# A change to a kernel

A Trainium2 kernel in raw Bass. Each change is traced through the code before it is run; then its result is given, and at the end why.

## The inputs

From the reference program:

~~~python
kernel_name = 'mk_conv_seq_d4_conv_nchw512_r2_ba6bea'
~~~

The reference program's inputs, by name, type and shape:

~~~text
x: float32 [8, 256, 32, 32]
L0_conv_gn_w: float32 [256]
L0_conv_gn_b: float32 [256]
L0_conv_qkv_w: float32 [768, 256]
L0_conv_qkv_b: float32 [768]
L0_conv_proj_w: float32 [256, 256]
L0_conv_proj_b: float32 [256]
L1_conv_pre_g: float32 [256]
L1_conv_pre_b: float32 [256]
L1_conv_norm_g: float32 [256]
L1_conv_norm_b: float32 [256]
L1_conv_post_g: float32 [256]
L1_conv_post_b: float32 [256]
L1_conv_pos_emb: float32 [1, 256, 32, 32]
L1_conv_wq: float32 [256, 256]
L1_conv_wk: float32 [256, 256]
L1_conv_wv: float32 [256, 256]
L1_conv_wq0: float32 [128, 256]
L1_conv_wq1: float32 [128, 256]
L1_conv_wk0: float32 [128, 256]
L1_conv_wk1: float32 [128, 256]
L1_conv_wv0: float32 [128, 256]
L1_conv_wv1: float32 [128, 256]
L1_conv_sa_w1: float32 [32, 256, 1, 1]
L1_conv_sa_b1: float32 [32]
L1_conv_sa_w2: float32 [32, 32, 3, 3]
L1_conv_sa_b2: float32 [32]
L1_conv_sa_w3: float32 [1, 32, 1, 1]
L1_conv_sa_b3: float32 [1]
L1_conv_ff_w1: float32 [256, 512]
L1_conv_ff_b1: float32 [256]
L1_conv_ff_w2: float32 [256, 256]
L1_conv_ff_b2: float32 [256]
L1_conv_out_w: float32 [256, 256]
L1_conv_out_b: float32 [256]
L2_conv_gn_w: float32 [256]
L2_conv_gn_b: float32 [256]
L2_conv_qkv_w: float32 [768, 256]
L2_conv_qkv_b: float32 [768]
L2_conv_proj_w: float32 [256, 256]
L2_conv_proj_b: float32 [256]
L3_conv_gn_w: float32 [256]
L3_conv_gn_b: float32 [256]
L3_conv_qkv_w: float32 [768, 256]
L3_conv_qkv_b: float32 [768]
L3_conv_out_w: float32 [256, 256]
L3_conv_out_b: float32 [256]
~~~

## The kernel

This version passes the check below. Parts that the changes do not touch are left out, as marked.

~~~python
from contextlib import ExitStack
import numpy as np
import concourse.bass as bass
from concourse import mybir
F32 = mybir.dt.float32
F32R = mybir.dt.float32r
ALU = mybir.AluOpType
ACT = mybir.ActivationFunctionType
AX = mybir.AxisListType
P = 128
SAMPLES = 8
C = 256
CT = C // P
SIDE = 32
T = SIDE * SIDE
HALF = 512
NH = T // HALF
D = 32
GROUP = 4
# ... lines 20 to 25 left out
BANKS = 8
ADDED = 6
RESIDENT = [("sa1", 192), ("sa2", 96), ("sa3", 128), ("ident", P), ("gmean", P)]
# ... lines 29 to 38 left out
def places(pack):
    at, c = {}, 0
    for n, width in pack:
        at[n] = (c, width)
        c += width
    return at, c
AT, COLS = places(RESIDENT)
STREAM_AT, STREAM_COLS = places(STREAM)
FOLD_AT, FOLD_COLS = places(FOLD)
EPS = {"0": 1e-5, "pre": 1e-6, "norm": 1e-6, "post": 1e-6, "2": 1e-5, "3": 1e-5}
class Attention:
    def __init__(self, kind, turn, sample):
        self.kind, self.turn, self.sample = kind, turn, sample
        self.wide = kind in "m3"
        self.ctiles = 2 if kind == "3" else 1
        self.steps = 2 if kind == "3" else 4
        self.per = 8 if self.wide else 32
        self.units = self.steps * self.per
# ... lines 57 to 63 stand in the diff
        return 0 if self.kind == "3" else s // NH
    def buf(self, s):
        return (self.ring + s) % Q_RING
class Between:
    def __init__(self, kind, turn, sample):
        self.kind, self.turn, self.sample = kind, turn, sample
QUARTERS = [(t, nh) for nh in range(NH) for t in range(CT)]
def tile(name, i, parts, at, step=1.0, out=1.5):
    return [(at + k * step, name, (i, k)) for k in range(parts)] + [(at + (parts - 1) * step + out, name + " out", i)]
def each(name, items, at, step=1.0):
    return [(at + k * step, name, i) for k, i in enumerate(items)]
def norm(name, at, lag, src, dst, one=1):
    return [(at, "aggr", name), (at + lag, "mean", name), (at + lag + one, "mean out", name),
# ... lines 77 to 82 stand in the diff
        out += tile(o, i, 2, at + 2 * n * step, step, 1.3 * step)
    return out
def group(g):
    return [(o, (g, nh)) for o in "kq" for nh in range(NH)]
def values(at, step):
    out = []
    for t in range(4):
        out += tile("v", t, 2, at + 2 * t * step, step, 1.3 * step)
    return out
def proj(kind):
    out = []
    for nh, at in ((0, 1), (1, 13)):
        for m in range(CT):
            out += tile("proj", (kind, nh, m), 2, at + m, 2, 1.5)
            out.append((at + m + 4.5 + m, "stats", ({"1": "e", "3": "m"}[kind], m, nh)))
    return out
WMAX = [(0, p) for p in range(QT * NH)]
def quads(pairs, at, step, apart):
    out = []
    for n, (s, quad) in enumerate(pairs):
        out.append((at + n * step, "quad", (s, quad)))
        out += [(at + n * step + j * apart, "max", (s, GROUP * quad + j)) for j in range(GROUP)]
    return out
def stacks(at, step):
    return each("stack", [(k, j) for k in ("k", 0, 1) for j in range(GROUP)], at, step)
def narrow_start(first, cols, early, step):
    return quads([(0, n) for n in range(QUADS)], first, step, step / GROUP) + [(cols, "cols", 0)] + \
        quads([(1, n) for n in range(EARLY_QUADS)], early, step, min(0.45, step / GROUP))
def stages(kind):
    if kind == "0":
        out = each("stats", [("f",) + q for q in QUARTERS], 0.5, 0.5) + norm("0", 2.6, 1.3, "f", "x", 0.4) + \
            projections(group(0), 9.5, 0.45) + stacks(12.2, 1.1) + values(13.5, 0.6) + \
# ... lines 115 to 123 stand in the diff
    elif kind == "m":
        out = projections(group(0)[2:] + group(1)[2:], 1, 0.4) + projections(group(0)[:2] + group(1)[:2], 4.4, 0.4) + \
            values(8, 0.4) + each("max", WMAX, 9.3, 0.4) + [(13.2, "cols", 0)]
# ... lines 127 to 133 stand in the diff
        out += norm("post", 36, 3, "o", "o") + each("res", QUARTERS, 46.5, 1) + \
            each("stats", [("x",) + q for q in QUARTERS], 51, 1) + norm("2", 55, 3, "x", "m") + \
            projections(group(0), 71.1, 1) + stacks(77.6, 2.5) + values(82.1, 2) + projections(group(1), 109.1, 1.7) + \
            narrow_start(86, 120.5, 118, 4)
    else:
        out = proj("3") + norm("3", 21, 3.5, "m", "x") + values(40.1, 1.6) + \
            projections(group(0)[2:] + group(1)[2:], 64.5, 2) + projections(group(0)[:2] + group(1)[:2], 97, 1.2) + \
            each("max", WMAX, 110, 1) + [(120, "cols", 0)]
    out.sort(key=lambda e: e[0])
    names = [name for _, name, _ in out]
    made = [k for k, n in enumerate(names) if n in "qk"]
    assert not made or max([k for k, n in enumerate(names) if n == "apply"] + [-1]) < made[0]
# ... lines 146 to 184 left out
def plan():
    behind = None
    for att, between in SLOTS:
        left = stages(between.kind) if between is not None else []
        if att is None:
# ... lines 190 to 192 left out
            for _, name, i in left:
                yield name, between, i
        else:
            for u in range(att.units):
# ... lines 197 to 200 left out
                while left and left[0][0] < u + 1:
                    _, name, i = left.pop(0)
                    yield name, between, i
            assert not left, (between.kind, left)
        behind = att
    if behind is not None:
# ... lines 207 to 213 stand in the diff
    elif _name in ("pos", "res"):
# ... lines 215 to 220 stand in the diff
    if not att.wide:
        for s in range(1, att.steps):
            n, r = divmod(u - first_quad(s), 4)
            if r == 0 and 0 <= n < QUADS and (s > 1 or n >= EARLY_QUADS):
                return s, n
    return None
# ... lines 227 to 254 left out
NAMES = "eaxomf"
def homes(turn):
    at = dict(zip(NAMES, (2, 3, 1, 4, 5, 0)))
    for _ in range(turn + 1):
        at = dict(zip(NAMES, (at["f"], at["x"], at["e"], at["a"], at["o"], at["m"])))
    return at
def build_program(nc, x, pos, resident, stream, fold, out):
    ctx = ExitStack()
    with ctx:
        base = [16512]
        def sb(name, shape, dt=F32, at=None):
            size = 4
            for n in shape[1:]:
                size *= n
            offset = base[0] if at is None else at
            if at is None:
                base[0] += -(-size // 32) * 32
                assert base[0] <= nc.sbuf_usable_end, (name, base[0])
            return nc.alloc_sbuf_tensor_at(name, list(shape), dt, offset=offset)
        W = sb("weights", [P, COLS])
        WS = sb("weight_stream", [P, 1536])
        FF = sb("ff2_ffo", [P, 512])
        WV3 = sb("wv3_wp3", [P, 512])
        BOUT = sb("folded_bias", [P, 4, CT])
# ... lines 279 to 284 stand in the diff
        QS = sb("q_stack", [P, Q_RING, GROUP, HALF], F32R)
        WLO = sb("wide_low", [P, CT, T], F32R)
        HIS = sb("high_parts", [P, 2, 2, T], F32R)
        pr_at = base[0]
        PR = sb("probs", [P, P_RING, 4, HALF])
        FOLDED = sb("fold_in", [P, FOLD_COLS], at=pr_at)
        STG = sb("low_parts", [P, 2, T], F32R)
        FULL = sb("full_parts", [P, 2, T], at=base[0] - 8 * T)
        ADD = sb("probs_added", [P, 4, HALF])
        AVS = sb("av_normed", [P, HALF])
        RT = sb("sums_turned", [P, HALF])
        NR = sb("neg_row", [P, 2, HALF], F32R)
        NT_ = sb("neg_max_t", [GROUP * QT, P], F32R)
        MC = sb("max_cols", [P, 2, NH, GROUP, QT])
        NM = sb("neg_max", [P, GROUP * QT])
        R = sb("recip", [P, HALF // D])
        ST = sb("stats", [P, CT, NH, 6])
        MV = sb("mean_var", [P, CT, 2])
        GM = sb("group_mean", [P, CT])
        DV = sb("deviation", [P, CT])
        SQ = sb("dev_squared", [P, CT])
        VE = sb("var_eps", [P, CT])
        RS = sb("rstd", [P, CT])
        GA = sb("gn_scale", [P, CT])
        GS = sb("gn_shift", [P, CT])
        PAUSE = sb("pause", [P, 1])
        PS = [ctx.enter_context(nc.psum_tensor(f"bank{i}", [P, HALF], F32)) for i in range(BANKS)]
        def sem(name):
            return ctx.enter_context(nc.semaphore(name))
        consts, loaded, fold_loaded = sem("consts"), sem("loaded"), sem("fold_loaded")
        x_loaded, pos_loaded, out_done = sem("x_loaded"), sem("pos_loaded"), sem("out_done")
        ws_loaded = sem("ws_loaded")
        full = [sem(f"full{i}") for i in range(BANKS)]
        read = [sem(f"read{i}") for i in range(BANKS)]
        p_used, p_added, out_ready = sem("p_used"), sem("p_added"), sem("out_ready")
        nm_ready, row_ready = sem("nm_ready"), sem("row_ready")
# ... lines 321 to 326 stand in the diff
        def stacks_done(att, s):
            return STACK[s] * (att.narrow0 + 1) + (16 * att.restored if s % NH == 0 else 0)
        def w(name, parts=P):
            a, n = AT[name]
            return W[0:parts, a:a + n]
        def wcol(name, i, parts=P, base=0):
            a, _ = AT[name]
            return W[base:base + parts, a + i:a + i + 1]
        def act_buf(turn, name):
            return BUF[homes(turn)[name]]
        EDGE = SIDE + 2
        def padded_image(turn):
            flat = act_buf(turn, "o")[0:3 * D, :, :].rearrange("p a b -> p (a b)")[:, 0:EDGE * EDGE]
            return flat.rearrange("p (r c) -> p r c", c=EDGE)
# ... lines 341 to 353 left out
        tiles = {}
        def until_full(eng, key):
            bank, _, n = tiles[key]
            eng.wait_ge(full[bank], n + 1)
            return PS[bank]
        def until_read(eng, key):
            bank, n, _ = tiles[key]
            eng.wait_ge(read[bank], n + 1)
        def reading(key):
            return read[tiles[key][0]]
        def filling(key):
            return full[tiles[key][0]]
        def half(nh):
            return slice(nh * HALF, (nh + 1) * HALF)
# ... lines 368 to 374 left out
        def _(pe):
            def mm(dst, lhsT, rhs, start, stop, **kw):
                return nc.tensor.matmul(dst, lhsT, rhs, start=start, stop=stop, **kw)
            count = {"ws": 0, "h": 0, "gn": 0, "turn": 0}
# ... lines 379 to 391 left out
            def give(key):
                count["turn"] += 1
                given[held.pop(key)] = count["turn"]
# ... lines 395 to 420 left out
            def sums(bank, probs, start, stop):
                for j in range(GROUP):
                    ins = mm(bank[D * j:D * j + D, :], ONES[:, 0:D], probs[:, j, :], start, stop,
# ... lines 424 to 427 left out
            def values_narrow(att, s, i):
# ... lines 429 to 433 left out
                for j in range(GROUP):
                    h = GROUP * att.head(s) + j
                    ins = mm(bank[D * j:D * j + D, :], VT[:, att.index % 2, i, D * h:D * h + D], probs[:, j, :],
                             i == 0, i == 7, tile_position=(0, D * j))
                if i < ADDED:
                    ins.then_inc(p_used, 1)
                if i == 7:
                    ins.then_inc(filling(key), 1)
            def sums_narrow(att, s, part):
                key = ("sums", att.index, s)
                if part < 2:
                    if part == 0:
                        take(key, True)
                    sums(PS[tiles[key][0]], narrow_probs(att, s, ADDED + part), part == 0, False).then_inc(p_used, 1)
                else:
                    pe.wait_ge(p_added, att.adds0 + att.adds * (s + 1))
                    sums(PS[tiles[key][0]], ADD, False, True).then_inc(filling(key), 1)
            def values_wide(att, s, kt):
# ... lines 452 to 454 left out
                for d, key in enumerate(keys):
# ... lines 456 to 458 left out
                    ins = mm(PS[tiles[key][0]][:, :], VT[:, att.index % 2, kt, col:col + P], probs, kt == 0, kt == 7)
                    if kt == 7 and d + 1 < att.ctiles:
                        ins.then_inc(filling(key), 1)
                if kt % 4 == 3:
                    ins.then_inc(p_used, 1)
# ... lines 464 to 468 left out
            def maximum(att, s, p):
# ... lines 470 to 480 left out
                for ct in range(att.ctiles):
                    g = att.head(s) + ct
                    ins = mm(bank[:, :], q[:, g, q0:q0 + P], k[:, g, half(kh)], ct == 0, ct == att.ctiles - 1)
                ins.then_inc(filling(key), 1)
            def quad(att, s, n):
# ... lines 486 to 493 left out
                for j, key in enumerate(keys):
                    r = slice(D * j, D * j + D)
                    mm(banks[j][:, :], HIS[r, g, 0, q0:q0 + P], HIS[r, g, 1, half(kh)], True, True,
                       tile_position=(D * j, 0)).then_inc(filling(key), 1)
# ... lines 498 to 534 left out
            def product(key, parts, part, dst, operands):
# ... lines 536 to 539 left out
                for k in range(part * n, (part + 1) * n):
                    lhsT, rhs, at = operands[k]
                    ins = mm(bank[dst, at], lhsT, rhs, k == 0 or operands[k - 1][2] != at,
                             k == len(operands) - 1 or operands[k + 1][2] != at)
                if part == parts - 1:
                    ins.then_inc(filling(key), 1)
# ... lines 546 to 550 left out
            pe.wait_ge(consts, CONSTS)
# ... lines 552 to 556 left out
            for i, (first, second) in enumerate((("ff2", "ffo"), ("wv3", "wp3"))):
                bank = take(("fold", i))
                for m in range(CT):
                    for k in range(CT):
                        ins = mm(bank[:, m * C:(m + 1) * C], folding(first)[:, k, m * P:(m + 1) * P],
                                 folding(second)[:, k, :], k == 0, k == CT - 1)
                ins.then_inc(filling(("fold", i)), 1)
            bank = take(("fold", 2))
            for i, (name, bias) in enumerate((("wp0", "bv0"), ("wp2", "bv2"), ("wp3", "bv3"), ("ffo", "bff2"))):
                for m in range(CT):
                    for k in range(CT):
                        c = CT * i + m
                        ins = mm(bank[:, c:c + 1], folding(name)[:, k, m * P:(m + 1) * P], wcol(bias, k), k == 0,
                                 k == CT - 1)
            ins.then_inc(filling(("fold", 2)), 1)
            for event, it, i in PLAN:
# ... lines 573 to 576 left out
                elif event == "mean":
# ... lines 578 to 580 left out
                    pe.wait_ge(gn_mean, count["gn"])
                    mm(bank[:, 0:CT], w("gmean"), MV[:, :, 0], True, True).then_inc(filling(key), 1)
                elif event == "var":
                    key = ("var", it.sample, i)
                    bank = take(key, True)
                    pe.wait_ge(gn_dev, count["gn"])
# ... lines 587 to 590 left out
                elif event == "proj":
                    (kind, nh, m), part = i
                    if i == ((kind, 0, 0), 0):
                        count["ws"] += 1
                        pe.wait_ge(ws_loaded, 16 * count["ws"])
                    if part == 0:
                        until_made(pe, it.after, nh)
                    product(("proj", it.sample, i[0]), 2, part, slice(0, P),
                            dense(stream_w(0), [act_buf(it.after.turn, it.after.dst)], m, nh))
                elif event == "sa1":
                    nh, part = i
                    pe.wait_ge(a_ready, RAISED[it.sample, "pos", (1, nh)])
                    w1 = w("sa1").rearrange("p (k n) -> p k n", k=CT)
                    product(("sa1", it.sample, nh), 2, part, slice(0, 3 * D),
                            [(w1[:, k, :], act_buf(it.turn, "a")[:, k, half(nh)], EVERY) for k in range(CT)])
# ... lines 606 to 612 stand in the diff
                            [(w2[:, dy, :], padded_image(it.turn)[:, dy + rows * nh:dy + rows * (nh + 1), 1:SIDE + 1],
# ... lines 614 to 620 stand in the diff
                    (nh, m), part = i
                    if i == ((0, 0), 0):
                        count["ws"] += 1
                        pe.wait_ge(ws_loaded, 16 * count["ws"])
                    if part == 0:
                        until_made(pe, it.after, nh)
                    product(("ff1", it.sample, i[0]), 4, part, slice(0, P),
                            dense(WS[:, 0:1024], [act_buf(it.turn, "o"), act_buf(it.turn, "m")], m, nh))
                elif event == "ffo":
                    (nh, m), part = i
                    if part == 0:
                        until_read(pe, ("ff1", it.sample, (nh, 1)))
                    product(("ffo", it.sample, i[0]), 2, part, slice(0, P),
                            dense(FF[:, :], [act_buf(it.turn, "f")], m, nh))
                elif event in ("q", "k"):
                    (g, nh), part = i
                    if event == ("q" if it.feeds.wide else "k") and i == ((0, 0), 0):
                        count["ws"] += 1
                        pe.wait_ge(ws_loaded, 16 * count["ws"])
                        pe.wait_ge(h_ready, count["h"])
                        if it.kind == "m":
                            pe.wait_ge(e_ready, COLOURED[it.sample, (1, 1)])
                    name = {"0": "x", "1": "o", "m": "f" if event == "q" else "o", "2": "m", "3": "x"}[it.kind]
                    wt = stream_w("qk".index(event)).rearrange("p (g k n) -> p g k n", g=2, k=CT)
                    product((event, it.feeds.index, i[0]), 2, part, slice(0, P),
                            [(wt[:, g, k, :], act_buf(it.turn, name)[:, k, half(nh)], EVERY) for k in range(CT)])
                elif event == "v":
                    four, part = i
                    if i == (0, 0):
                        pe.wait_ge(h_ready, count["h"])
                    src = act_buf(it.turn, {"0": "x", "1": "o", "m": "o", "2": "m", "3": "x"}[it.kind])
                    wt = (WV3[:, :] if it.kind == "3" else stream_w(2)).rearrange("p (k n) -> p k n", k=CT)
                    product(("v", it.feeds.index, four), 2, part, slice(0, P),
                            [(src[:, k, (2 * four + t) * P:(2 * four + t + 1) * P], wt[:, k, :],
# ... lines 655 to 662 stand in the diff
                    maximum(it.feeds, *i)
                elif event == "cols":
                    columns(it.feeds, i)
            assert not held
        @block.scalar
        def _(act):
            act.wait_ge(loaded, 16)
            count = {"coef": 0, "out": 0}
            def score(att, u):
# ... lines 672 to 679 left out
                bank = until_full(act, key)
                act.activation(PR[:, m % P_RING, j, :], bank[:, :], ACT.Exp, scale=att.scale).then_inc(reading(key), 1)
            for event, it, i in PLAN:
                if event == "score":
                    score(it, i)
                elif event == "apply":
                    name, src, dst, t, nh = i
                    if (t, nh) == (0, 0):
                        count["coef"] += 1
# ... lines 689 to 725 stand in the diff
                    bank = until_full(act, key)
                    act.activation(act_buf(it.turn, "o")[:, m, half(nh)], bank[:, :], ACT.Identity,
                                   bias=BOUT[:, 3, m:m + 1]).then_inc(reading(key), 1)
                elif event in ("q out", "k out"):
                    att = it.feeds
                    g, nh = i
                    name = event[0]
                    o, cols = "qk".index(name), half(nh)
                    key = (name, att.index, i)
                    bank = until_full(act, key)
                    bias = 0.0 if it.kind in "1m" else wcol(f"b{name}{it.kind}", g)
# ... lines 737 to 749 left out
                    act.activation(high, bank[:, :], ACT.Identity, bias=bias).then_inc(hi_done, 1)
                    act.activation(whole, bank[:, :], ACT.Identity, bias=bias).then_inc(reading(key), 1)
                elif event == "v out":
                    key = ("v", it.feeds.index, i)
                    bank = until_full(act, key)
                    act.activation(VT[:, it.feeds.index % 2, 2 * i:2 * i + 2, :].rearrange("p a b -> p (a b)"),
                                   bank[:, :], ACT.Identity).then_inc(reading(key), 1)
        @block.vector
        def _(dve):
            dve.wait_ge(loaded, 16)
            count = {"vec": 0, "gn": 0, "h": 0, "x": 0, "rstd": 0}
            own = {}
            def mark(name, ins):
                ins.then_inc(vec, 1)
                count["vec"] += 1
                own[name] = count["vec"]
            def after(name):
                dve.wait_ge(vec, own[name])
            def maximum(att, s, p):
                turn = att.step0 + s
                if att.wide:
                    qt, kh = divmod(p, NH)
                    j = 0
                else:
                    qt, kh, j = p // (NH * GROUP), p // GROUP % NH, p % GROUP
# ... lines 775 to 779 left out
                dve.tensor_reduce(cols[:, kh, j, qt:qt + 1], bank[:, :], AX.X, ALU.max).then_inc(reading(key), 1)
# ... lines 781 to 785 left out
            def columns(att, s):
# ... lines 787 to 790 left out
                dve.tensor_copy(NT_[0:att.cols, :], bank[0:att.cols, 0:P]).then_inc(reading(key), 1)
            def turn_sums(att, s):
# ... lines 793 to 799 left out
                dve.transpose(RT[:, :], bank[:, :]).then_inc(reading(key), 1)
# ... lines 801 to 806 left out
            def normalize(att, s):
                after("turned")
                cols = half(s % NH)
                dst = act_buf(att.turn, att.dst)
                key = ("av", att.index, s)
                if att.ctiles == 1:
                    if att.kind == "1" and s == 0:
                        dve.wait_ge(e_ready, COLOURED[att.sample, (1, 1)])
# ... lines 815 to 819 left out
                    dve.tensor_tensor(dst[:, att.head(s), cols], bank[:, :], RT[:, :], ALU.mult)\
                       .then_inc(reading(key), 1)
                else:
# ... lines 823 to 827 left out
                    for d, k in enumerate((key, last)):
                        dve.tensor_tensor(AVS[:, :], PS[tiles[k][0]][:, :], RT[:, :], ALU.mult).then_inc(reading(k), 1)
                        until_read(dve, k)
                        ins = dve.scalar_tensor_tensor(out=dst[:, d, cols], in0=AVS[:, :], scalar=BOUT[:, 2, d:d + 1],
                                                       in1=dst[:, d, cols], op0=ALU.add, op1=ALU.add)
                        if d == 0:
                            mark("half", ins)
                            after("half")
                    ins.then_inc(out_ready, 1)
            def rest(att, u):
                for s, p in maxima_at(att, u):
                    maximum(att, s, p)
                for what, do in ((TURNED, turn_sums), (INVERTED, invert), (BACK, turn_back), (NORMED, normalize)):
                    s = after_step(att, u, what)
                    if s is not None:
                        do(att, s)
# ... lines 844 to 852 stand in the diff
            ins.then_inc(reading(("fold", 2)), 1)
            until_read(dve, ("fold", 2))
            for event, it, i in PLAN:
                if event == "rest":
                    rest(it, i)
                elif event == "stats":
# ... lines 859 to 861 left out
                    elif src == "o":
                        until_read(dve, ("ffo", it.sample, (nh, t)))
                    elif src in "ax":
                        dve.wait_ge(a_ready, RAISED[it.sample, "pos" if src == "a" else "res", (t, nh)])
                    else:
                        until_read(dve, ("proj", it.sample, (it.kind, nh, t)))
                    mark("stats", dve.bn_stats(ST[:, t, nh, :], act_buf(it.turn, src)[:, t, half(nh)]))
                elif event == "aggr":
                    after("stats")
                    dve.memset(PAUSE[:, :], 0.0)
                    for t in range(CT):
                        ins = dve.bn_aggr(MV[:, t, :], ST[:, t, :, :].rearrange("p a b -> p (a b)"))
                    ins.then_inc(gn_mean, 1)
                    count["gn"] += 1
                    dve.wait_ge(gn_mean, count["gn"])
                elif event == "mean out":
                    key = ("mean", it.sample, i)
                    bank = until_full(dve, key)
                    mark("dev", dve.tensor_tensor(DV[:, :], MV[:, :, 0], bank[:, 0:CT], ALU.subtract))
                    after("dev")
                    dve.tensor_tensor(SQ[:, :], DV[:, :], DV[:, :], ALU.mult).then_inc(gn_dev, 1)
                    dve.tensor_scalar(GM[:, :], bank[:, 0:CT], -1.0, None, ALU.mult).then_inc(reading(key), 1)
                elif event == "var out":
                    key = ("var", it.sample, i)
                    bank = until_full(dve, key)
                    dve.tensor_scalar(VE[:, :], bank[:, 0:CT], EPS[i], None, ALU.add).then_inc(reading(key), 1)
                elif event == "coef":
                    count["rstd"] += 1
                    dve.wait_ge(gn_rstd, count["rstd"])
                    if count["h"]:
                        dve.wait_ge(h_ready, count["h"])
                    mark("scale", dve.tensor_tensor(GA[:, :], RS[:, :], w(f"gw{i}"), ALU.mult))
                    after("scale")
                    for t in range(CT):
                        ins = dve.scalar_tensor_tensor(out=GS[:, t:t + 1], in0=GM[:, t:t + 1], scalar=GA[:, t:t + 1],
                                                       in1=wcol(f"gb{i}", t), op0=ALU.mult, op1=ALU.add)
                    ins.then_inc(gn_coef, 1)
                elif event == "apply":
                    count["h"] += 1
                elif event == "proj out":
                    kind, nh, m = i
                    name, b = ("e", 0) if kind == "1" else ("m", 1)
                    res = act_buf(it.turn, name)
                    key = ("proj", it.sample, i)
                    bank = until_full(dve, key)
# ... lines 907 to 912 stand in the diff
                    columns(it.feeds, i)
        @block.gpsimd
        def _(pool):
            pool.memset(ONES[:, :], 1.0).then_inc(consts, 1)
            pool.memset(POWER[:, :], -0.5).then_inc(consts, 1)
            pool.memset(NR[:, :, :].bitcast(F32), 0.0).then_inc(consts, 1)
            pool.memset(ONEROW[:, :].bitcast(F32), 0.0).then_inc(consts, 1)
            pool.wait_ge(consts, CONSTS - 1)
            pool.memset(ONEROW[0:1, :].bitcast(F32), 1.0).then_inc(consts, 1)
            pool.wait_ge(consts, CONSTS)
            count = {"add": 0}
            def until_free(att, s):
                if s:
                    until_full(pool, ("sums", att.index, s - 1))
                elif att.index:
                    prior = ATTS[att.index - 1]
                    until_full(pool, ("sums", prior.index, prior.steps - 1))
            def score(att, u):
                s, r = divmod(u, att.per)
                if att.wide:
# ... lines 933 to 939 left out
                    else:
                        pool.wait_ge(p_added, count["add"])
                        one = ADD[:, 0, :]
                    pool.tensor_tensor(ADD[:, 0, :], one, two, ALU.add).then_inc(p_added, 1)
                else:
# ... lines 945 to 947 left out
                    until_read(pool, ("score", att.index, u))
                    m, js = att.item0 + u // 4, slice(j - 1, j + 1)
                    one, two = PR[:, (m - 1) % P_RING, js, :], PR[:, m % P_RING, js, :]
                    if i == 1 and j == 1:
                        until_free(att, s)
                    if i > 1:
                        pool.wait_ge(p_added, count["add"] - 1)
                        one = ADD[:, js, :]
                    pool.tensor_tensor(ADD[:, js, :], one, two, ALU.add).then_inc(p_added, 1)
                count["add"] += 1
            for event, it, i in PLAN:
                if event == "score":
                    score(it, i)
                elif event == "var out":
                    until_read(pool, ("var", it.sample, i))
                    pool.tensor_tensor(RS[:, :], VE[:, :], POWER[:, :], ALU.pow).then_inc(gn_rstd, 1)
                elif event == "pos":
                    t, nh = i
                    pool.wait_ge(pos_loaded, 16 * (it.sample + 1))
                    pool.wait_ge(h_ready, SCALED[it.sample, "pre", i])
                    a, f = act_buf(it.turn, "a")[:, t, half(nh)], act_buf(it.turn, "f")[:, t, half(nh)]
                    pool.tensor_tensor(a, a, f, ALU.add).then_inc(a_ready, 1)
                elif event == "border":
                    pool.memset(padded_image(it.turn), 0.0).then_inc(border, 1)
                elif event == "res":
                    t, nh = i
                    pool.wait_ge(h_ready, SCALED[it.sample, "post", i])
                    z, res = act_buf(it.turn, "o")[:, t, half(nh)], act_buf(it.turn, "x")[:, t, half(nh)]
# ... lines 976 to 982 stand in the diff
                elif event in ("q out", "k out"):
                    g, nh = i
                    name = event[0]
                    o, cols = "qk".index(name), half(nh)
                    until_read(pool, (name, it.feeds.index, i))
                    if it.feeds.wide:
                        kind = it.feeds.kind
                        low, whole = wide_part(kind, name, "lo")[:, g, cols], FULL[:, g, cols]
# ... lines 991 to 995 left out
        def _(sp):
# ... lines 997 to 999 left out
            for _, between in SLOTS:
# ... lines 1001 to 1003 left out
            def weights():
                name, width = LOADS[order.pop(0)]
                a, _ = STREAM_AT[name]
# ... lines 1007 to 1010 left out
            def k_stack(att, g, j, done):
                if j == 0:
# ... lines 1013 to 1015 left out
                    if att.restores:
                        rows = KS[96:97, GROUP * g:GROUP * g + GROUP, :].rearrange("o h (a n) -> o (h a) n", n=P)
                        sp.wait_ge(consts, CONSTS)
# ... lines 1019 to 1022 left out
                for i, part in enumerate((k_hi, k_hi, k_lo)):
                    sp.dma_start(KS[D * i:D * i + D, GROUP * g + j, :].bitcast(F32), part).then_inc(done, 16)
            def q_stack(att, s, j, done):
                g, qs = s // NH, half(s % NH)
                if j == 0:
                    until_scored(("q", att.buf(s)))
                    held["q", att.buf(s)] = ("score", att.index, 32 * s + 31)
                    sp.wait_ge(lo_ready, 8 * att.index + 4 * g + 3 + s % NH)
                r = slice(D * j, D * j + D)
                q_hi, q_lo = HIS[r, g, 0, qs].bitcast(F32), STG[r, 0, qs].bitcast(F32)
                for i, part in enumerate((q_hi, q_lo, q_hi)):
                    sp.dma_start(QS[D * i:D * i + D, att.buf(s), j, :].bitcast(F32), part).then_inc(done, 16)
            def row(att, s):
                until_read(sp, ("cols", att.index, s))
                if att.wide:
                    dst = NR[0:1, s % 2, :].rearrange("o (a n) -> o a n", n=P)
                else:
                    dst = QS[96:97, att.buf(s), :, :].rearrange("o h n -> o (h n)")\
                        .rearrange("o (a n) -> o a n", n=P)
                sp.dma_start(dst.bitcast(F32), NT_[0:att.cols, :].bitcast(F32)).then_inc(row_ready, 16)
            def rest(att, u):
# ... lines 1044 to 1054 left out
                if att.kind == "3" and after_step(att, u, NORMED) == att.steps - 1:
                    sp.wait_ge(out_ready, 2 * att.sample + 2)
                    sp.dma_start(rows_of(out[att.sample]), act_buf(att.turn, "m")[:, :, :]).then_inc(out_done, 16)
            sp.dma_start(act_buf(-1, "f")[:, :, :], rows_of(x[0])).then_inc(x_loaded, 16)
            sp.dma_start(W[:, :], resident).then_inc(loaded, 16)
            weights()
            sp.dma_start(FOLDED[:, :], fold).then_inc(fold_loaded, 16)
            sp.dma_start(act_buf(0, "f")[:, :, :], rows_of(pos)).then_inc(pos_loaded, 16)
            for event, it, i in PLAN:
# ... lines 1064 to 1068 left out
                elif event == "ffo out" and i == (1, 1):
                    if it.turn < SAMPLES:
                        until_full(sp, ("ffo", it.sample, i))
                        sp.dma_start(act_buf(it.turn, "f")[:, :, :], rows_of(pos)).then_inc(pos_loaded, 16)
# ... lines 1073 to 1104 left out
def lay_out(a):
    f = np.float32
    def rows(m, order):
# ... lines 1108 to 1141 left out
    v["sa1"] = moving(np.tile(one["sa_w1"].reshape(D, C), (3, 1)))
    v["sa2"] = padded(one["sa_w2"].transpose(3, 1, 2, 0).reshape(3 * D, 3 * D))
    v["sa3"] = padded(np.tile(one["sa_w3"].reshape(1, D), (P, 1)).T)
# ... lines 1145 to 1148 left out
    v["bsa1"] = padded(np.tile(one["sa_b1"], 3)[:, None])
    v["bsa2"] = padded(one["sa_b2"][:, None])
    v["bsa3"] = np.tile(one["sa_b3"], P)[:, None]
# ... lines 1152 to 1155 left out
        return np.ascontiguousarray(np.concatenate([v[n] for n, _ in names], axis=1))
    return packed(RESIDENT), packed(STREAM), packed(FOLD)
def kernel(**inputs):
    import concourse.bacc as bacc
    from concourse.bass_utils import run_bass_kernel_spmd
    resident, stream, fold = lay_out(inputs)
# ... lines 1162 to 1172 left out
~~~

## The check

Each version is built for the chip and then run in the instruction-level simulator with its race detector on. The run must end, and the outputs must be finite and agree with the reference within bounds. A version can fail by a data race, a semaphore race, a deadlock, NaN or inf, wrong values, a read of memory that it has not written, or a refusal by the build. The simulator fills memory that was never written with NaN and refuses most reads of bytes that still belong to an earlier tile.

## Change 1, to the kernel above

~~~diff
--- before.py
+++ after.py
@@ -57,7 +57,7 @@
         self.adds = 7 if self.wide else 2 * (ADDED - 1)
         self.maxima = QT * NH * (1 if self.wide else GROUP)
         self.cols = QT if self.wide else GROUP * QT
-        self.scale = 1.0 / float(np.sqrt({"m": P, "3": C}.get(kind, D)))
+        self.scale = 1.0 / float(np.sqrt({"m": 4 * P, "3": C}.get(kind, D)))
         self.dst = {"0": "a", "1": "a", "m": "o", "2": "x", "3": "m"}[kind]
         self.ring = {"0": 0, "2": 1, "1": 2}.get(kind, 0)
     def head(self, s):
@@ -77,6 +77,8 @@
             (at + 2 * lag + one, "var", name), (at + 2 * lag + 2 * one, "var out", name),
             (at + 2 * lag + 3 * one, "coef", name)] + \
         each("apply", [(name, src, dst) + q for q in QUARTERS], at + 2 * lag + 4 * one, lag / 4)
+def curve(name, i, at):
+    return [(at, name + " mix", i)]
 def projections(names, at, step):
     out = []
     for n, (o, i) in enumerate(names):
@@ -115,9 +117,9 @@
             projections(group(1), 24.5, 0.5) + narrow_start(14.25, 27.4, 28, 1.4)
     elif kind == "1":
         out = proj("1") + norm("pre", 21, 3.5, "e", "a") + each("pos", QUARTERS, 33.8, 1) + [(38, "border", 0)] + \
-            each("stats", [("a",) + q for q in QUARTERS], 40, 1) + tile("sa1", 0, 2, 43) + tile("sa1", 1, 2, 45) + \
-            norm("norm", 44.5, 3.5, "a", "o") + tile("sa2", 0, 3, 50.5) + tile("sa2", 1, 3, 53.5) + \
-            tile("sa3", 0, 1, 60) + tile("sa3", 1, 1, 62) + each("spatial", QUARTERS, 63.8, 1.5)
+            each("stats", [("a",) + q for q in QUARTERS], 40, 1) + tile("sa1", 0, 2, 43) + curve("sa1", 0, 46.5) + tile("sa1", 1, 2, 45) + curve("sa1", 1, 48.5) + \
+            norm("norm", 44.5, 3.5, "a", "o") + tile("sa2", 0, 3, 51) + curve("sa2", 0, 55.5) + tile("sa2", 1, 3, 54) + curve("sa2", 1, 58.5) + \
+            tile("sa3", 0, 1, 60.5) + curve("sa3", 0, 63) + tile("sa3", 1, 1, 62) + curve("sa3", 1, 64.5) + each("spatial", QUARTERS, 65, 1.0)
         out = [(at + (3.5 if name == "apply" and i[0] == "norm" else 0), name, i) for at, name, i in out]
         out += projections(group(0), 67.1, 1) + stacks(74.6, 2.7) + values(78.1, 2) + projections(group(1), 109.1, 1.7) + \
             narrow_start(86, 120.5, 118, 4)
@@ -127,7 +129,7 @@
     elif kind == "2":
         out = []
         for n, (nh, m) in enumerate((nh, m) for nh in range(NH) for m in range(CT)):
-            out += tile("ff1", (nh, m), 4, 2.1 + 5 * n, 1.2)
+            out += tile("ff1", (nh, m), 4, 2.1 + 5 * n, 1.2) + curve("ff1", (nh, m), 2.1 + 5 * n + 6)
         for n, (nh, m) in enumerate((nh, m) for nh in range(NH) for m in range(CT)):
             out += tile("ffo", (nh, m), 2, 24.1 + 2.4 * n, 1.2)
             out.append((27.5 + 2.4 * n, "stats", ("o", m, nh)))
@@ -207,7 +209,8 @@
         for k in range(TAIL):
             yield "rest", behind, behind.units + k
 PLAN = list(plan())
-SCALED, RAISED, COLOURED = {}, {}, {}
+SCALED, RAISED, COLOURED, MIXED, CURVED = {}, {}, {}, {}, {}
+_curves = 0
 for _name, _it, _i in PLAN:
     if _name == "apply":
         SCALED[_it.sample, _i[0], _i[3:]] = len(SCALED) + 1
@@ -215,6 +218,12 @@
         RAISED[_it.sample, _name, _i] = len(RAISED) + 1
     elif _name == "spatial":
         COLOURED[_it.sample, _i] = len(COLOURED) + 1
+    elif _name in ("sa1 out", "sa2 out", "ff1 out"):
+        _curves += 1
+        if _name == "ff1 out":
+            CURVED[_it.sample, _i] = _curves
+    elif _name in ("sa1 mix", "sa2 mix", "sa3 mix"):
+        MIXED[_it.sample, _name[:3], _i] = len(MIXED) + 1
 def first_quad(s):
     return 32 * (s - 1) - 4 * EARLY_QUADS + 2
 def quads_at(att, u):
@@ -279,6 +288,7 @@
         ONES = sb("ones", [P, P])
         ONEROW = sb("one_row", [P, P], F32R)
         POWER = sb("power", [P, 2])
+        HALVED = sb("halved_bias", [P, 5])
         BUF = [sb(f"act{i}", [P, CT, T]) for i in range(6)]
         VT = sb("v_tokens", [P, 2, T // P, C])
         KS = sb("k_stack", [P, 2 * GROUP, T], F32R)
@@ -321,6 +331,7 @@
         stacked = [sem(f"stack_ready{i}") for i in range(4)]
         lo_ready, hi_done = sem("lo_ready"), sem("hi_done")
         gn_mean, gn_dev, gn_var, gn_rstd, gn_coef = (sem("gn_" + n) for n in ("mean", "dev", "var", "rstd", "coef"))
+        curved, mixed = sem("curved"), sem("mixed")
         h_ready, a_ready, e_ready, border, vec = (sem(n) for n in ("h_ready", "a_ready", "e_ready", "border", "vec"))
         CONSTS = 5
         STACK = [16 * 24, 16 * 12, 16 * 24, 16 * 12]
@@ -606,7 +617,7 @@
                 elif event == "sa2":
                     nh, part = i
                     if part == 0:
-                        until_read(pe, ("sa1", it.sample, 1))
+                        pe.wait_ge(mixed, MIXED[it.sample, "sa1", 1])
                     w2 = w("sa2", 3 * D).rearrange("p (k n) -> p k n", k=3)
                     rows = SIDE // NH
                     product(("sa2", it.sample, nh), 3, part, slice(0, D),
@@ -614,7 +625,7 @@
                               EVERY) for dy in range(3)])
                 elif event == "sa3":
                     nh, _ = i
-                    until_read(pe, ("sa2", it.sample, nh))
+                    pe.wait_ge(mixed, MIXED[it.sample, "sa2", nh])
                     product(("sa3", it.sample, nh), 1, 0, slice(0, P),
                             [(w("sa3", D), act_buf(it.turn, "f")[0:D, 0, half(nh)], EVERY)])
                 elif event == "ff1":
@@ -655,8 +666,10 @@
                               slice(t * C, (t + 1) * C)) for t in range(2) for k in range(CT)])
                 elif event in ("q out", "k out", "v out"):
                     give((event[0], it.feeds.index, i))
-                elif event.endswith(" out"):
+                elif event.endswith(" out") and event != "ff1 out":
                     give((event[:-4], it.sample, i))
+                elif event == "ff1 mix":
+                    give(("ff1", it.sample, i))
                 elif event == "quad":
                     quad(it.feeds, *i)
                 elif event == "max":
@@ -689,37 +702,28 @@
                         act.wait_ge(gn_coef, count["coef"])
                     act.activation(act_buf(it.turn, dst)[:, t, half(nh)], act_buf(it.turn, src)[:, t, half(nh)],
                                    ACT.Identity, scale=GA[:, t:t + 1], bias=GS[:, t:t + 1]).then_inc(h_ready, 1)
-                elif event == "sa1 out":
-                    if i == 0:
-                        act.wait_ge(border, it.sample + 1)
-                    key = ("sa1", it.sample, i)
+                elif event in ("sa1 out", "sa2 out"):
+                    key = (event[:3], it.sample, i)
                     bank = until_full(act, key)
-                    rows = SIDE // NH
-                    for j in range(3):
-                        ins = act.activation(
-                            padded_image(it.turn)[D * j:D * j + D, 1 + rows * i:1 + rows * (i + 1), 2 - j:2 - j + SIDE],
-                            bank[D * j:D * j + D, :].rearrange("p (r c) -> p r c", c=SIDE), ACT.Silu,
-                            bias=wcol("bsa1", 0, D, D * j))
-                    ins.then_inc(reading(key), 1)
-                elif event == "sa2 out":
-                    key = ("sa2", it.sample, i)
-                    bank = until_full(act, key)
-                    act.activation(act_buf(it.turn, "f")[0:D, 0, half(i)], bank[0:D, :], ACT.Silu,
-                                   bias=wcol("bsa2", 0, D)).then_inc(reading(key), 1)
+                    rows, b = (3 * D, 0) if event == "sa1 out" else (D, 1)
+                    f = act_buf(it.turn, "f")
+                    act.activation(f[0:rows, 1, half(i)], bank[0:rows, :], ACT.Tanh, bias=HALVED[0:rows, b:b + 1],
+                                   scale=0.5).then_inc(curved, 1)
+                    act.activation(f[0:rows, 0, half(i)], bank[0:rows, :], ACT.Identity,
+                                   bias=wcol("b" + event[:3], 0, rows)).then_inc(reading(key), 1)
                 elif event == "sa3 out":
                     key = ("sa3", it.sample, i)
                     bank = until_full(act, key)
-                    act.activation(act_buf(it.turn, "f")[:, 1, half(i)], bank[:, :], ACT.Sigmoid,
-                                   bias=wcol("bsa3", 0)).then_inc(reading(key), 1)
+                    act.activation(act_buf(it.turn, "f")[:, 1, half(i)], bank[:, :], ACT.Tanh,
+                                   bias=HALVED[:, 2:3], scale=0.5).then_inc(reading(key), 1)
                 elif event == "ff1 out":
                     nh, m = i
                     if i == (0, 0) and it.turn >= 2:
                         count["out"] += 16
                         act.wait_ge(out_done, count["out"])
-                    key = ("ff1", it.sample, i)
-                    bank = until_full(act, key)
-                    act.activation(act_buf(it.turn, "f")[:, m, half(nh)], bank[:, :], ACT.Silu,
-                                   bias=wcol("bff1", m)).then_inc(reading(key), 1)
+                    bank = until_full(act, ("ff1", it.sample, i))
+                    act.activation(act_buf(it.turn, "f")[:, m, half(nh)], bank[:, :], ACT.Tanh,
+                                   bias=HALVED[:, 3 + m:4 + m], scale=0.5).then_inc(curved, 1)
                 elif event == "ffo out":
                     nh, m = i
                     key = ("ffo", it.sample, i)
@@ -844,9 +848,14 @@
                 s = columns_at(att, u)
                 if s is not None:
                     columns(att, s)
-            for i, dst in enumerate((FF, WV3)):
+            for i, (dst, factor) in enumerate(((FF, 0.5), (WV3, 1.0))):
                 bank = until_full(dve, ("fold", i))
-                dve.tensor_copy(dst[:, :], bank[:, :]).then_inc(reading(("fold", i)), 1)
+                dve.tensor_scalar(dst[:, :], bank[:, :], factor, None, ALU.mult).then_inc(reading(("fold", i)), 1)
+            a, _ = AT["sa2"]
+            mark("halved", dve.tensor_scalar(W[:, a:a + 224], W[:, a:a + 224], 0.5, None, ALU.mult))
+            a, _ = AT["bsa1"]
+            mark("halved", dve.tensor_scalar(HALVED[:, :], W[:, a:a + 5], 0.5, None, ALU.mult))
+            after("halved")
             bank = until_full(dve, ("fold", 2))
             for i, name in enumerate(("bp0", "bp2", "bp3", "bffo")):
                 ins = dve.tensor_tensor(BOUT[:, i, :], bank[:, CT * i:CT * i + CT], w(name), ALU.add)
@@ -907,6 +916,37 @@
                     dve.scalar_tensor_tensor(out=res[:, m, half(nh)], in0=bank[:, :], scalar=BOUT[:, b, m:m + 1],
                                              in1=res[:, m, half(nh)], op0=ALU.add, op1=ALU.add)\
                        .then_inc(reading(key), 1)
+                elif event == "sa1 mix":
+                    if i == 0:
+                        dve.wait_ge(border, it.sample + 1)
+                    until_read(dve, ("sa1", it.sample, i))
+                    rows, f = SIDE // NH, act_buf(it.turn, "f")
+                    for j in range(3):
+                        r = slice(D * j, D * j + D)
+                        u, v = (f[r, k, half(i)].rearrange("p (r c) -> p r c", c=SIDE) for k in (1, 0))
+                        ins = dve.scalar_tensor_tensor(
+                            out=padded_image(it.turn)[r, 1 + rows * i:1 + rows * (i + 1), 2 - j:2 - j + SIDE],
+                            in0=u, scalar=1.0, in1=v, op0=ALU.add, op1=ALU.mult)
+                    ins.then_inc(mixed, 1)
+                elif event == "sa2 mix":
+                    until_read(dve, ("sa2", it.sample, i))
+                    u, v = (act_buf(it.turn, "f")[0:D, k, half(i)] for k in (1, 0))
+                    dve.scalar_tensor_tensor(out=v, in0=u, scalar=1.0, in1=v, op0=ALU.add, op1=ALU.mult)\
+                       .then_inc(mixed, 1)
+                elif event == "sa3 mix":
+                    until_read(dve, ("sa3", it.sample, i))
+                    u = act_buf(it.turn, "f")[:, 1, half(i)]
+                    dve.tensor_scalar(u, u, 1.0, None, ALU.add).then_inc(mixed, 1)
+                elif event == "ff1 mix":
+                    nh, m = i
+                    dve.wait_ge(curved, CURVED[it.sample, i])
+                    key = ("ff1", it.sample, i)
+                    bank, f = PS[tiles[key][0]], act_buf(it.turn, "f")[:, m, half(nh)]
+                    mark("curve", dve.scalar_tensor_tensor(out=f, in0=bank[:, :], scalar=wcol("bff1", m), in1=f,
+                                                           op0=ALU.add, op1=ALU.mult))
+                    after("curve")
+                    dve.scalar_tensor_tensor(out=f, in0=bank[:, :], scalar=wcol("bff1", m), in1=f, op0=ALU.add,
+                                             op1=ALU.add).then_inc(reading(key), 1)
                 elif event == "max":
                     maximum(it.feeds, *i)
                 elif event == "cols":
@@ -976,7 +1016,7 @@
                     pool.tensor_tensor(res, res, z, ALU.add).then_inc(a_ready, 1)
                 elif event == "spatial":
                     t, nh = i
-                    until_read(pool, ("sa3", it.sample, nh))
+                    pool.wait_ge(mixed, MIXED[it.sample, "sa3", nh])
                     a, f = act_buf(it.turn, "a"), act_buf(it.turn, "f")
                     pool.tensor_tensor(f[:, t, half(nh)], a[:, t, half(nh)], f[:, 1, half(nh)], ALU.mult)\
                         .then_inc(e_ready, 1)
~~~

### Trace

1. Hunks in order.
   - `scale` for kind "m" uses 4*P.
   - `curve` adds "mix" events, and kinds "1" and "2" are re-timed.
   - PLAN counting adds `MIXED` and `CURVED`.
   - SBUF gains `HALVED` [P,5]; semaphores `curved` and `mixed` are new.
   - PE: sa2 and sa3 wait on `mixed`, and the ff1 bank is given at "ff1 mix".
   - ACT: Silu and Sigmoid become Tanh and Identity into buffer f.
   - DVE setup scales FF, W[sa2..sa3] and the biases.
   - DVE gains four mix handlers.
   - Pool: spatial waits on `mixed`.

2. Algebra first. Sigmoid(x) = (1+tanh(x/2))/2. ACT makes tanh(0.5·bank + HALVED), which is tanh((bank+b)/2). The sa1 mix (u+1)*v is twice the silu, and `W[:, a:a + 224]` times 0.5 covers sa2 (columns 192..287) and sa3 (288..415), since 96+128 = 224. The ident columns start at 416 and stay whole. So sa2 sees 2·silu with half weights, and sa3 likewise. The biases themselves are not doubled or halved twice.

3. For sa3, u+1 is twice the sigmoid, so spatial's f is doubled. Who consumes it? `"m": "f" if event == "q" else "o"` makes q of the m attention the printed consumer, and `bias = 0.0 if it.kind in "1m"` leaves no bias, so q is exactly doubled. The scores and their row maximum double together, and 1/sqrt(4·P) is half of 1/sqrt(P). The values cancel.

4. For ff1, the first DVE op gives (bank+b)·tanh and the second adds (bank+b), so f is 2·silu. FF is scaled by 0.5, WV3 by 1.0. The ffo bias comes from fold 2, which reads the unscaled "ffo". Consistent.

5. `HALVED` copies five columns from AT["bsa1"]. Columns 0, 1, 2 and 3..4 must be bsa1, bsa2, bsa3 and bff1. The rest of RESIDENT is left out, so adjacency cannot be confirmed on the page; the order of the printed `v["bsa1"]`, `v["bsa2"]`, `v["bsa3"]` fits it.

6. Are the setup writes ordered before their readers? DVE starts with `dve.wait_ge(loaded, 16)`, marks vec 1 and 2, and `after("halved")` waits for 2. The second instruction reads bias columns that the first does not write. PE reads sa2 only after `mixed`, which DVE raises later. ACT reads HALVED after sa1 is full; sa1 waited on `a_ready`, Pool's pos waited on h_ready from ACT's apply, and ACT waited on gn_coef from DVE. The chain reaches back to setup.

7. Timeline of kind "1":
   - sa1 parts at 43, 44, out 45.5, mix 46.5; second 45, 46, out 47.5, mix 48.5.
   - sa2 at 51..53, out 54.5, mix 55.5; second 54..56, out 57.5, mix 58.5.
   - apply "norm" at 55.5+3.5 = 59.
   - sa3 at 60.5, out 62, mix 63; second 62, out 63.5, mix 64.5.
   - spatial 65, 66, 67, 68.

   Every new wait names an event earlier in PLAN: sa2 at 51 waits for mix 48.5, sa3 at 60.5 for 55.5, spatial at 65 for 63. No cycle arises from these.

8. Does sa1 out overwrite pos data in f too soon? It writes f[0:96, 0 and 1, half(i)]. PE sa1 waits for RAISED pos (1,nh), and QUARTERS runs (0,0),(1,0),(0,1),(1,1), so for nh=0 both pos additions of that half are done, and for nh=1 all four. The Pool reads precede ACT's write through `a_ready` and `full`.

9. Can sa2 out overwrite f while sa1 mix still reads? PE's first sa2 part waits `MIXED[..."sa1", 1]`, the later of the two mixes, and ACT waits for the sa2 bank. Then sa3 out overwrites f[:,1,half]; its matmul waited on sa2 mix of that half. Spatial writes f[:,0,half] after sa3 mix, which followed ACT's read of a full sa3 bank, so the matmul had read it. Each of these overwrites has an edge.

10. DVE waits `until_read` for sa1, raised by the second activation only. Is the Tanh output complete? Both are on ACT, and the Trainium skill's PSUM page states that ScalarE's queue is strict FIFO, with engine-attached increments firing on completion. The second activation's increment thus follows the first in that queue. The DVE reads occur after that increment; no other ordering evidence is printed.

11. The removed ACT wait on `border` guarded the padded image in o. The writer is now DVE, and it has `dve.wait_ge(border, it.sample + 1)` at i == 0; i == 1 follows on DVE. The apply that overwrites o is on ACT behind sa2 out of half 1 at 57.5, whose `until_full` means PE has read the image, and PE had waited for DVE's writes.

12. Counts. `curved` gets 2 from sa1, 2 from sa2 and 4 from ff1 per sample, all from ACT in PLAN order, and `_curves` counts the same three names. `mixed` gets 6 per sample, all from DVE; ff1 mix does not raise it and is not in MIXED. The maxima are 64 and 48.

13. The ff1 bank: does `read` rise once per use? ACT now raises only `curved`; DVE's last op raises `reading(key)`. PE gives the bank at the mix. ff1 tile n takes at 2.1+5n, out +5.1, mix +6, next take +5: two overlap, as many as before, when the out at +5.1 also came after the next take. The last mix is at 23.1, before ffo at 24.1. The allocator body is left out. ACT's read and DVE's reads of one bank are ordered by `curved`, so no bank collision.

14. DVE hazards: the second ff1 op reads f written by the first, with mark and `after("curve")` between. Operands: one PSUM input plus f plus a pointer scalar, within the PSUM page's one-tensor limit. In sa1 mix, u and v both start at partition 32j, so the VectorE page's different-quadrant hang does not apply. Shapes are [32,16,32] on all three operands. sa2 and sa3 mixes are elementwise in place on whole equal patterns. ffo's `until_read` now meets DVE's final write, and (nh,1) follows (nh,0) on DVE.

15. Space grows by 32 bytes per partition; the total cannot be formed from the printed lines.

16. Weighing: no fault was found. The riskiest new access is ACT's early write of f over pos data, closed by PE's wait on `RAISED[it.sample, "pos", (1, nh)]`. Remaining doubt rests on the unseen bias layout and the bank allocator. The forecast is a pass.

Verdict before the run: it passes the check (chance of passing: 85 in 100).

### Result

The version passed the check. It also gave the right result on a Trainium2 chip.

## Why change 1 passed

A near version was refused by the build:

~~~text
ValueError: I-47439: Engine Pool is invalid for TensorScalarPtr instruction. Must be DVE. A scalar_tensor_tensor runs only on the Vector engine (DVE), and the compiler refuses the program. Use nc.vector.scalar_tensor_tensor
  line 1199, in kernel: build_program(nc, *args, out)
  line 947, in build_program: @block.gpsimd
  line 1010, in _: pool.scalar_tensor_tensor(out=f[:, t, half(nh)], in0=f[:, 1, half(nh)], scalar=1.0,
~~~

From that version to this one (the hunks that bear on the fault; 7 others are left out):

~~~diff
--- before.py
+++ after.py
@@ -119,6 +119,6 @@
         out = proj("1") + norm("pre", 21, 3.5, "e", "a") + each("pos", QUARTERS, 33.8, 1) + [(38, "border", 0)] + \
             each("stats", [("a",) + q for q in QUARTERS], 40, 1) + tile("sa1", 0, 2, 43) + curve("sa1", 0, 46.5) + tile("sa1", 1, 2, 45) + curve("sa1", 1, 48.5) + \
-            norm("norm", 44.5, 3.5, "a", "o") + tile("sa2", 0, 3, 52.5) + curve("sa2", 0, 57) + tile("sa2", 1, 3, 55.5) + curve("sa2", 1, 60) + \
-            tile("sa3", 0, 1, 62) + tile("sa3", 1, 1, 64) + each("spatial", QUARTERS, 66, 1.5)
+            norm("norm", 44.5, 3.5, "a", "o") + tile("sa2", 0, 3, 51) + curve("sa2", 0, 55.5) + tile("sa2", 1, 3, 54) + curve("sa2", 1, 58.5) + \
+            tile("sa3", 0, 1, 60.5) + curve("sa3", 0, 63) + tile("sa3", 1, 1, 62) + curve("sa3", 1, 64.5) + each("spatial", QUARTERS, 65, 1.0)
         out = [(at + (3.5 if name == "apply" and i[0] == "norm" else 0), name, i) for at, name, i in out]
         out += projections(group(0), 67.1, 1) + stacks(74.6, 2.7) + values(78.1, 2) + projections(group(1), 109.1, 1.7) + \
@@ -223,5 +223,5 @@
         if _name == "ff1 out":
             CURVED[_it.sample, _i] = _curves
-    elif _name in ("sa1 mix", "sa2 mix"):
+    elif _name in ("sa1 mix", "sa2 mix", "sa3 mix"):
         MIXED[_it.sample, _name[:3], _i] = len(MIXED) + 1
 def first_quad(s):
@@ -931,4 +934,8 @@
                     dve.scalar_tensor_tensor(out=v, in0=u, scalar=1.0, in1=v, op0=ALU.add, op1=ALU.mult)\
                        .then_inc(mixed, 1)
+                elif event == "sa3 mix":
+                    until_read(dve, ("sa3", it.sample, i))
+                    u = act_buf(it.turn, "f")[:, 1, half(i)]
+                    dve.tensor_scalar(u, u, 1.0, None, ALU.add).then_inc(mixed, 1)
                 elif event == "ff1 mix":
                     nh, m = i
@@ -1006,8 +1017,8 @@
                 elif event == "spatial":
                     t, nh = i
-                    until_read(pool, ("sa3", it.sample, nh))
+                    pool.wait_ge(mixed, MIXED[it.sample, "sa3", nh])
                     a, f = act_buf(it.turn, "a"), act_buf(it.turn, "f")
-                    pool.scalar_tensor_tensor(out=f[:, t, half(nh)], in0=f[:, 1, half(nh)], scalar=1.0,
-                                              in1=a[:, t, half(nh)], op0=ALU.add, op1=ALU.mult).then_inc(e_ready, 1)
+                    pool.tensor_tensor(f[:, t, half(nh)], a[:, t, half(nh)], f[:, 1, half(nh)], ALU.mult)\
+                        .then_inc(e_ready, 1)
                 elif event in ("q out", "k out"):
                     g, nh = i
~~~

The change rebuilds Silu and Sigmoid from Tanh, so sa3 needs u+1. The near version broke on the engine for that sum. A one-instruction form on Pool, `pool.scalar_tensor_tensor(... scalar=1.0, in1=a ...)`, is what the near version had, and the build refused it: "Engine Pool is invalid for TensorScalarPtr instruction. Must be DVE." That rule comes from the message.

Here the sum is split. DVE runs `dve.tensor_scalar(u, u, 1.0, None, ALU.add).then_inc(mixed, 1)` in "sa3 mix". Pool then only multiplies, with `pool.tensor_tensor(..., ALU.mult)`, after `pool.wait_ge(mixed, MIXED[it.sample, "sa3", nh])`. The split adds the event to the schedule with `curve("sa3", 0, 63)` and `curve("sa3", 1, 64.5)`, and to `MIXED`, so the wait has its own count.

All remaining `scalar_tensor_tensor` calls shown stand in the vector block. The factor of 2 left in f by u+1 is undone by `"m": 4 * P` inside the square root, q having no bias in kind "m".

The trace in hindsight. The forecast was right. The deciding steps are 3 (the doubled q against `4 * P`) and 7 to 12 (the `mixed` edges and counts). Step 1 is false in one detail: kind "2" is not re-timed, since its ff1 and ffo times stay and only the ff1 mix events are added. Recounted: 96+128 = 224, six `mixed` and eight `curved` per sample, 48 and 64 over eight samples, and ff1 mixes ending at 23.1 before 24.1.

Gaps: step 14 checks operands on DVE but no step asks which engine may run `scalar_tensor_tensor`, the point the near version failed. Of spatial's writes, step 9 tests only `f[:,0,half]`; spatial also writes `f[:, 1, half]` in place, after the t=0 read on Pool.

Steps 5 and 13 rested on left-out lines (bias order, bank allocator); the pass settles both for this run. Step 10 leans on ScalarE's FIFO order.

To carry over. When a change fuses an add and a multiply into `scalar_tensor_tensor`, check that it is issued on the Vector engine: per the build's message, Pool is refused. If the add moves to DVE instead, check that the Pool multiply waits on DVE's increment for that half.
